# A change to a kernel

A Trainium2 kernel in Tile for eight cores. Each change is traced through the code before it is run; then its result is given, and at the end why.

## The inputs

From the reference program:

~~~python
kernel_name = 'mk_adaln_d1_jaxref_r4_db5dc2'
_drawn_inputs = setup_float32
def setup_float32(seed: int=0):
    np.random.seed(seed)
    _w = jnp.asarray
    def _L0_attn_setup():
        import jax, jax.numpy as jnp
        import numpy as np
        NEG_INF = -1e+30
        key = jax.random.key(0)
        k1, k2, k3 = jax.random.split(key, 3)
        B, S, D, H = (4, 512, 256, 16)
        dk = D // H
        x = jax.random.normal(k1, (B, S, D), dtype=jnp.float32)
        bound = 1.0 / np.sqrt(D)
        W_qkv = jax.random.uniform(k2, (3, H, dk, D), dtype=jnp.float32, minval=-bound, maxval=bound)
        W_o = jax.random.uniform(k3, (D, H * dk), dtype=jnp.float32, minval=-bound, maxval=bound)
        return {'x': x, 'W_qkv': W_qkv, 'W_o': W_o}
    _L0_attn_in = _L0_attn_setup()
    def _L0_ffn_setup():
        import jax, jax.numpy as jnp
        import numpy as np
        N_EMBD = 256
        EXPERT_SIZES = [(4, 256), (4, 512)]
        TOP_K = 2
        B, S = (1, 512)
        WIDTHS = []
        for count, size in EXPERT_SIZES:
            WIDTHS += [size] * count
        OFFSETS = np.concatenate([[0], np.cumsum(WIDTHS)]).astype(np.int64)
        E = len(WIDTHS)
        TOTAL_W = int(OFFSETS[-1])
        MAX_W = max(WIDTHS)
        def _stack_experts(w1, w2):
            W1e, W2e = ([], [])
            for e in range(E):
                off, wd = (int(OFFSETS[e]), WIDTHS[e])
                pad = MAX_W - wd
                W1e.append(jnp.pad(w1[:, off:off + wd], ((0, 0), (0, pad))))
                W2e.append(jnp.pad(w2[off:off + wd, :], ((0, pad), (0, 0))))
            return (jnp.stack(W1e), jnp.stack(W2e))
        key = jax.random.key(0)
        k1, k2, k3, k4 = jax.random.split(key, 4)
        x = jax.random.normal(k1, (B, S, N_EMBD), jnp.float32)
        router_w = jax.random.normal(k2, (E, N_EMBD), jnp.float32) * 0.02
        w1 = jax.random.truncated_normal(k3, -3.0, 3.0, (N_EMBD, TOTAL_W), jnp.float32) * 0.02
        w2 = jax.random.truncated_normal(k4, -3.0, 3.0, (TOTAL_W, N_EMBD), jnp.float32) * 0.02
        return {'x': x, 'router_w': router_w, 'w1': w1, 'w2': w2}
    _L0_ffn_in = _L0_ffn_setup()
    _L0_c = _w((lambda *s: np.random.randn(*s).astype(np.float32) * 0.05)(4, 256))
    _L0_wmod = _w((lambda *s: np.random.randn(*s).astype(np.float32) * 0.05)(256, 6 * 256) * 256 ** (-0.5))
    _d = {'L0_attn_x': _L0_attn_in['x'], 'L0_attn_W_qkv': _L0_attn_in['W_qkv'], 'L0_attn_W_o': _L0_attn_in['W_o'], 'L0_ffn_router_w': _L0_ffn_in['router_w'], 'L0_ffn_w1': _L0_ffn_in['w1'], 'L0_ffn_w2': _L0_ffn_in['w2'], 'L0_c': _L0_c, 'L0_wmod': _L0_wmod}
    _x0 = _d['L0_attn_x']
    _d['L0_attn_x'] = jax.random.normal(jax.random.fold_in(jax.random.key(0), 1), (4, 2048, 256), dtype=_x0.dtype)
    del _x0
    return _d
def setup_float32(seed=0):
    import zlib
    import numpy as np
    out = dict(_drawn_inputs(seed))
    spreads = {}
    factors = {'L0_attn_W_qkv': 8.0,
     'L0_attn_W_o': 8.0,
     'L0_ffn_router_w': 7.796,
     'L0_ffn_w1': 7.461,
     'L0_ffn_w2': 6.823,
     'L0_c': 5.581,
     'L0_wmod': 5.455}
    for name, (base, spread) in spreads.items():
        noise = np.random.default_rng([zlib.crc32(name.encode()), seed]).standard_normal(out[name].shape)
        drawn = base * np.exp(spread * noise) if base else spread * noise
        out[name] = jnp.asarray(drawn.astype(out[name].dtype))
    for name, factor in factors.items():
        out[name] = (out[name] * factor).astype(out[name].dtype)
    return out
def setup_inputs():
    return {k: jnp.asarray(v).astype(jnp.bfloat16) for k, v in setup_float32(0).items()}
~~~

## The kernel

This version passes the check below.

~~~python
import concourse.bass as bass
from concourse import mybir
from concourse.masks import make_identity
F32 = mybir.dt.float32
BF = mybir.dt.bfloat16
F16 = mybir.dt.float16
U32 = mybir.dt.uint32
ALU = mybir.AluOpType
ACT = mybir.ActivationFunctionType
AX = mybir.AxisListType
EPS = 1e-5
NCH = 4
def input_shard_spec():
    return {
        "L0_attn_x": (("core_a", "core_b"), None, None),
        "L0_c": (("core_a", "core_b"), None),
    }
def kernel(tc, ins, outs):
    nc = tc.nc
    x_in = ins["L0_attn_x"]
    wqkv = ins["L0_attn_W_qkv"]
    wo = ins["L0_attn_W_o"]
    rw = ins["L0_ffn_router_w"]
    w1 = ins["L0_ffn_w1"]
    w2 = ins["L0_ffn_w2"]
    c_in = ins["L0_c"]
    wmod = ins["L0_wmod"]
    out = outs[0]
    pid = nc.partition_id()
    par = nc.snap(pid % 2) if hasattr(nc, "snap") else pid % 2
    import contextlib
    es = contextlib.ExitStack()
    with es:
        K = es.enter_context(tc.sbuf_pool(name="const", bufs=1))
        W = es.enter_context(tc.sbuf_pool(name="work", bufs=2))
        PB = es.enter_context(tc.sbuf_pool(name="pbuf", bufs=4))
        PSE = es.enter_context(tc.psum_pool(name="pse", bufs=3))
        PSM = es.enter_context(tc.psum_pool(name="psm", bufs=3))
        PSX = es.enter_context(tc.psum_pool(name="psx", bufs=1))
        PSC = es.enter_context(tc.psum_pool(name="psc", bufs=1))
        rr = [0]
        def bank(wide=False, dt=F32):
            n = 512 if dt == F32 else 1024
            if wide:
                rr[0] += 1
                k = rr[0] % 7
                if k in (0, 2, 4):
                    t = PSE.tile([128, n], dt, name="exw", tag="exp")
                    return t[:]
                if k in (1, 3, 5):
                    t = PSM.tile([128, n], dt, name="maw", tag="max")
                    return t[:]
            t = PSX.tile([128, n], dt, name="msw", tag="misc")
            return t[:]
        nc.scalar.preload_act_table_set("natural_log_exp_and_others")
        xk = K.tile([128, 16, 256], BF, name="xk")
        xo = K.tile([128, 8, 256], BF, name="xo")
        xv = x_in[:, :, :].rearrange("b (t r two) d -> b two r t d", t=16, r=64, two=2)
        xov = x_in[:, :, :].rearrange("b (i r two) d -> b two r i d", i=8, r=128, two=2)
        wq_n = K.tile([128, 6, 256], BF, name="wq_n")
        wqv = wqkv[:, :, :, :].rearrange("q h k d -> (q h k) d").rearrange("(t p) d -> p t d", p=128)
        cT = K.tile([128, 2], BF, name="cT")
        nc.scalar.dma_start(out=cT[:], in_=c_in[0, :].rearrange("(k p) -> p k", p=128))
        wm = K.tile([128, 2, 1536], BF, name="wm")
        wmv = wmod[:, :].rearrange("(k p) n -> p k n", p=128)
        nc.scalar.dma_start(out=wm[:, :, 0:512], in_=wmv[:, :, 0:512])
        nc.scalar.dma_start(out=wq_n[:], in_=wqv)
        for c in range(NCH):
            nc.sync.dma_start(out=xk[0:64, 4 * c:4 * c + 4, :], in_=xv[0, bass.ds(par, 1), :, 4 * c:4 * c + 4, :])
            nc.sync.dma_start(out=xk[64:128, 4 * c:4 * c + 4, :], in_=xv[0, bass.ds(1 - par, 1), :, 4 * c:4 * c + 4, :])
        wo_n = K.tile([128, 2, 256], BF, name="wo_n")
        rw_n = K.tile([8, 256], BF, name="rw_n")
        w1s = K.tile([128, 2, 3072], BF, name="w1s")
        w2s = K.tile([128, 24, 256], BF, name="w2s")
        def late_loads():
            nc.sync.dma_start(out=wm[:, :, 512:1536], in_=wmv[:, :, 512:1536])
            nc.sync.dma_start(out=wo_n[:], in_=wo[:, :].rearrange("(t p) f -> p t f", p=128))
            nc.sync.dma_start(out=rw_n[:], in_=rw[:, :])
            nc.sync.dma_start(out=xo[:], in_=xov[0, bass.ds(par, 1), :, :, :])
            yield
            for k in range(2):
                nc.sync.dma_start(out=w1s[:, k, :], in_=w1[128 * k:128 * k + 128, :])
            for k in range(2):
                nc.sync.dma_start(out=w2s[:, 12 * k:12 * k + 12, :], in_=w2[1536 * k:1536 * k + 1536, :].rearrange("(k p) n -> p k n", p=128))
            yield
        ones = K.tile([128, 512], BF, name="ones")
        zz = K.tile([128, 256], BF, name="zz")
        nc.vector.memset(ones[:], 1.0)
        nc.vector.memset(zz[:], 0.0)
        idf = K.tile([128, 128], F32, name="idf")
        idb = K.tile([128, 128], BF, name="idb")
        make_identity(nc, idf[:])
        nc.gpsimd.tensor_copy(out=idb[:], in_=idf[:])
        pari = K.tile([128, 1], F32, name="pari")
        c01 = K.tile([128, 2], F32, name="c01")
        nc.vector.memset(c01[:, 0:1], 0.0)
        nc.vector.memset(c01[:, 1:2], 1.0)
        nc.vector.tensor_copy(out=pari[:], in_=c01[:, bass.ds(par, 1)])
        iot = K.tile([128, 64], F32, name="iot")
        nc.gpsimd.iota(iot[:], pattern=[[1, 64]], base=0, channel_multiplier=0, allow_small_or_imprecise_dtypes=True)
        pidx = K.tile([128, 1], F32, name="pidx")
        nc.gpsimd.iota(pidx[:], pattern=[[0, 1]], base=0, channel_multiplier=1, allow_small_or_imprecise_dtypes=True)
        hi64 = K.tile([128, 1], F32, name="hi64")
        nc.vector.tensor_scalar(out=hi64[:], in0=pidx[:], scalar1=64.0, scalar2=None, op0=ALU.is_ge)
        kpos = K.tile([128, 1], F32, name="kpos")
        t1 = K.tile([128, 1], F32, name="t1")
        nc.vector.tensor_scalar(out=t1[:], in0=hi64[:], scalar1=-2.0, scalar2=1.0, op0=ALU.mult, op1=ALU.add)
        nc.vector.tensor_tensor(out=t1[:], in0=t1[:], in1=pari[:], op=ALU.mult)
        nc.vector.tensor_scalar(out=kpos[:], in0=hi64[:], scalar1=-127.0, scalar2=None, op0=ALU.mult)
        nc.vector.tensor_tensor(out=t1[:], in0=t1[:], in1=kpos[:], op=ALU.add)
        nc.vector.tensor_scalar(out=kpos[:], in0=pidx[:], scalar1=2.0, scalar2=t1[:], op0=ALU.mult, op1=ALU.add)
        qpos = K.tile([128, 64], F32, name="qpos")
        nc.vector.tensor_scalar(out=qpos[:], in0=iot[:], scalar1=2.0, scalar2=pari[:], op0=ALU.mult, op1=ALU.add)
        m64 = K.tile([128, 64], F16, name="m64")
        nc.vector.tensor_scalar(out=m64[:], in0=qpos[:], scalar1=kpos[:], scalar2=None, op0=ALU.is_ge)
        mn64 = K.tile([128, 64], BF, name="mn64")
        nc.vector.tensor_scalar(out=mn64[:], in0=m64[:], scalar1=-1.0, scalar2=1e30, op0=ALU.add, op1=ALU.mult)
        mA = K.tile([128, 128], BF, name="mA")
        mB = K.tile([128, 128], BF, name="mB")
        nc.vector.memset(mA[:], 1.0)
        nc.vector.memset(mB[:], 0.0)
        nc.vector.tensor_copy(out=mA[:, 0:64], in_=m64[:])
        nc.vector.tensor_copy(out=mB[:, 64:128], in_=m64[:])
        mneg = K.tile([128, 2, 128], BF, name="mneg")
        for i, m in enumerate((mA, mB)):
            pt = bank(True, BF)[:, 0:128]
            nc.tensor.transpose(pt, m[:], idb[:])
            nc.vector.tensor_scalar(out=mneg[:, i, :], in0=pt, scalar1=-1.0, scalar2=1e30, op0=ALU.add, op1=ALU.mult)
        idbX = K.tile([128, 128], BF, name="idbX")
        mnegX = K.tile([128, 2, 128], BF, name="mnegX")
        mn64X = K.tile([128, 64], BF, name="mn64X")
        for dst, src in ((idbX, idb), (mnegX, mneg), (mn64X, mn64)):
            for h in range(2):
                nc.scalar.dma_start(out=dst[64 * h:64 * h + 64], in_=src[64 - 64 * h:128 - 64 * h])
        epsT = K.tile([128, 1], F32, name="epsT")
        nc.vector.memset(epsT[:], EPS)
        iot8 = K.tile([128, 8], F32, name="iot8")
        nc.gpsimd.iota(iot8[:], pattern=[[1, 8]], base=0, channel_multiplier=0, allow_small_or_imprecise_dtypes=True)
        cf = K.tile([128, 2], F32, name="cf")
        ce = K.tile([128, 2], F32, name="ce")
        nc.vector.tensor_copy(out=cf[:], in_=cT[:])
        nc.scalar.activation(ce[:], cf[:], ACT.Exp, scale=-1.0)
        nc.vector.tensor_scalar(out=ce[:], in0=ce[:], scalar1=1.0, scalar2=None, op0=ALU.add)
        nc.vector.reciprocal(out=ce[:], in_=ce[:])
        nc.vector.tensor_tensor(out=cf[:], in0=cf[:], in1=ce[:], op=ALU.mult)
        cc2 = K.tile([128, 2, 2], BF, name="cc2")
        nc.vector.tensor_copy(out=cc2[:, :, 0], in_=cf[:])
        nc.vector.tensor_tensor(out=cc2[:, :, 1], in0=cf[:], in1=cc2[:, :, 0], op=ALU.subtract)
        modp = K.tile([128, 4, 2], F32, name="modp")
        def mod_pp(a0, blks):
            pmod = bank(True)
            for a, blk in enumerate(blks):
                for dt in range(2):
                    o = 2 * (2 * a + dt)
                    for k in range(2):
                        nc.tensor.matmul(pmod[:, o:o + 2], wm[:, k, 256 * blk + 128 * dt:256 * blk + 128 * dt + 128], cc2[:, k, :], start=(k == 0), stop=(k == 1))
            pm4 = W.tile([128, 4, 2], F32, name="pm4")
            nc.vector.tensor_copy(out=pm4[:].rearrange("p a b -> p (a b)"), in_=pmod[:, 0:8])
            dst = modp[:, a0:a0 + 2, :].rearrange("p a b -> p (a b)")
            nc.vector.tensor_tensor(out=dst, in0=pm4[:, :, 0], in1=pm4[:, :, 1], op=ALU.add)
            nc.vector.tensor_scalar(out=modp[:, a0 + 1, :], in0=modp[:, a0 + 1, :], scalar1=1.0, scalar2=None, op0=ALU.add)
        mod_pp(0, (0, 1))
        gaB = K.tile([128, 256], F32, name="gaB")
        gbB = K.tile([128, 256], F32, name="gbB")
        cB = K.tile([128, 2, 2, 128], BF, name="cB")
        def mod_late():
            mod_pp(2, (3, 4))
            for k in range(2):
                for x_ in range(2):
                    nc.vector.tensor_copy(out=cB[:, k, x_, :], in_=cc2[:, k, x_:x_ + 1].to_broadcast([128, 128]))
            for g, blk in ((gaB, 2), (gbB, 5)):
                pg = bank(False)
                n = 0
                for k in range(2):
                    for x_ in range(2):
                        nc.tensor.matmul(pg[:, 0:256], cB[:, k, x_, :], wm[:, k, 256 * blk:256 * blk + 256], start=(n == 0), stop=(n == 3))
                        n += 1
                sg = W.tile([128, 256], F32, name="sg")
                nc.vector.tensor_scalar(out=sg[:], in0=pg[:, 0:256], scalar1=0.0, scalar2=2.0, op0=ALU.is_ge, op1=ALU.mult)
                nc.vector.tensor_scalar(out=sg[:], in0=sg[:], scalar1=-1.0, scalar2=None, op0=ALU.add)
                nc.vector.tensor_tensor(out=g[:], in0=pg[:, 0:256], in1=sg[:], op=ALU.mult)
                nc.vector.tensor_scalar(out=g[:], in0=g[:], scalar1=0.25, scalar2=None, op0=ALU.max)
                nc.gpsimd.tensor_tensor(out=g[:], in0=g[:], in1=sg[:], op=ALU.mult)
                yield
        wT = [[K.tile([128, 2, 128], BF, name=f"wT{i}{t}") for t in range(2)] for i in range(2)]
        wvT = K.tile([128, 2, 256], BF, name="wvT")
        for t in (2, 3, 0, 1, 4, 5):
            for d in range(2):
                pt = bank(True, BF)[:, 0:128]
                nc.tensor.transpose(pt, wq_n[:, t, 128 * d:128 * d + 128], idb[:])
                if t < 4:
                    for tt in range(2):
                        nc.vector.tensor_copy(out=wT[t // 2][tt][:, d, :].rearrange("p (j r a) -> p j r a", j=2, a=4)[:, :, :, 2 * (t % 2):2 * (t % 2) + 2],
                                              in_=pt.rearrange("p (a t j r) -> p t j r a", a=2, t=2, j=2)[:, tt])
                else:
                    nc.vector.tensor_copy(out=wvT[:, d, 128 * (t - 4):128 * (t - 4) + 128], in_=pt)
        wop = K.tile([128, 2, 16, 32], BF, name="wop")
        woT = K.tile([128, 4, 256], BF, name="woT")
        rwT = K.tile([128, 2, 8], F32, name="rwT")
        def w_late():
            nc.gpsimd.memset(wop[:], 0.0)
            for t in range(2):
                src = wo_n[:, t, :].rearrange("p (h k) -> p h k", h=16)
                nc.gpsimd.tensor_copy(out=wop[:, t, :, 0:16], in_=src)
                nc.gpsimd.tensor_copy(out=wop[:, t, :, 16:31], in_=src[:, :, 0:15])
            for g in range(4):
                for t in range(2):
                    pt = bank(False, BF)[:, 0:128]
                    nc.tensor.transpose(pt, wop[:, t, 4 * g:4 * g + 4, :].rearrange("p h k -> p (h k)"), idb[:])
                    nc.vector.tensor_copy(out=woT[:, g, 128 * t:128 * t + 128], in_=pt)
            for d in range(2):
                pt = bank(False, BF)[:, 0:128]
                nc.tensor.transpose(pt[:, 0:8], rw_n[:, 128 * d:128 * d + 128], idb[0:8, 0:8])
                nc.vector.tensor_copy(out=rwT[:, d, :], in_=pt[:, 0:8])
                yield
        K64 = [K.tile([128, 8, 512], BF, name=f"K64_{c}") for c in range(NCH)]
        VT = [K.tile([128, 4, 16, 32], F16, name=f"VT{c}") for c in range(NCH)]
        QB = [K.tile([128, 8, 256], BF, name=f"QB{i}") for i in range(2)]
        for c in range(2):
            for j in range(2):
                nc.gpsimd.dma_start(out=QB[c][64 * j + 48:64 * j + 64, :, :], in_=zz[:])
        for c in range(NCH):
            for j in range(2):
                (nc.scalar if c == 0 else nc.gpsimd).dma_start(out=K64[c][64 * j + 48:64 * j + 64, :, :], in_=ones[:])
            nc.gpsimd.memset(VT[c][:, :, :, 31:32], 1.0)
        def ln_stats(xt_list, n):
            st = W.tile([128, n, 6], F32, name=f"st{n}", tag=f"st{n}")
            mv = W.tile([128, n, 2], F32, name=f"mv{n}", tag=f"mv{n}")
            rs = W.tile([128, n], F32, name=f"rs{n}", tag=f"rs{n}")
            nb = W.tile([128, n], F32, name=f"nb{n}", tag=f"nb{n}")
            for i, xt in enumerate(xt_list):
                nc.vector.bn_stats(out=st[:, i, :], in_=xt)
                nc.vector.bn_aggr(out=mv[:, i, :], in_=st[:, i, :])
            nc.scalar.activation(rs[:], mv[:, :, 1], ACT.Ln, bias=epsT[:])
            nc.scalar.activation(rs[:], rs[:], ACT.Exp, scale=-0.5)
            nc.vector.tensor_tensor(out=nb[:], in0=mv[:, :, 0], in1=rs[:], op=ALU.mult)
            nc.vector.tensor_scalar(out=nb[:], in0=nb[:], scalar1=-1.0, scalar2=None, op0=ALU.mult)
            return rs, nb
        Q64s = {}
        res = {}
        def prep(c):
            wide = c == 0
            rs, nb = ln_stats([xk[:, 4 * c + t, :] for t in range(4)], 4)
            xh = K.tile([128, 4, 256], F32, name="xh")
            for t in range(4):
                (nc.vector if c == 0 else nc.gpsimd).tensor_scalar(out=xh[:, t, :], in0=xk[:, 4 * c + t, :], scalar1=rs[:, t:t + 1], scalar2=nb[:, t:t + 1], op0=ALU.mult, op1=ALU.add)
            yield
            hf = K.tile([128, 2, 512], F32, name="hf")
            hh = W.tile([128, 2, 512], BF, name="hh")
            hl = W.tile([128, 2, 512], BF, name="hl")
            for d in range(2):
                pt = bank(wide)
                for t in range(4):
                    nc.tensor.transpose(pt[:, 128 * t:128 * t + 128], xh[:, t, 128 * d:128 * d + 128], idf[:])
                nc.scalar.activation(hf[:, d, :], pt, ACT.Identity, scale=modp[:, 1, d:d + 1], bias=modp[:, 0, d:d + 1])
                if c == 0:
                    nc.scalar.activation(hh[:, d, :], pt, ACT.Identity, scale=modp[:, 1, d:d + 1], bias=modp[:, 0, d:d + 1])
                else:
                    nc.gpsimd.tensor_copy(out=hh[:, d, :], in_=hf[:, d, :])
                (nc.vector if c == 0 else nc.gpsimd).tensor_tensor(out=hl[:, d, :], in0=hf[:, d, :], in1=hh[:, d, :], op=ALU.subtract)
                yield
            if not wide:
                yield
                yield
            Q64 = QB[c % 2]
            Q64s[c] = Q64
            if c >= 2:
                for j in range(2):
                    nc.sync.dma_start(out=Q64[64 * j + 48:64 * j + 49, :, :], in_=zz[0:8, :])
            kd = W.tile([128, 2, 2, 512], BF, name="kd")
            qd = W.tile([128, 2, 2, 256], BF, name="qd")
            for t in range(2):
                pk = bank(wide)
                n = 0
                for d in range(2):
                    for src in (hh, hl):
                        nc.tensor.matmul(pk, wT[1][t][:, d, :], src[:, d, :], start=(n == 0), stop=(n == 3))
                        n += 1
                nc.scalar.copy(kd[:, t, 0, :], pk)
                nc.vector.tensor_tensor(out=kd[:, t, 1, :], in0=pk, in1=kd[:, t, 0, :], op=ALU.subtract)
                yield
                pq = bank(wide)
                n = 0
                for d in range(2):
                    for src in (hh, hl):
                        rhs = src[:, d, :].rearrange("p (t r) -> p t r", t=4)[:, :, 0:64]
                        nc.tensor.matmul(pq[:, 0:256], wT[0][t][:, d, :], rhs, start=(n == 0), stop=(n == 3))
                        n += 1
                nc.scalar.copy(qd[:, t, 0, :], pq[:, 0:256])
                nc.vector.tensor_tensor(out=qd[:, t, 1, :], in0=pq[:, 0:256], in1=qd[:, t, 0, :], op=ALU.subtract)
                yield
            for j in range(2):
                for s, hl_ in enumerate((0, 0, 1)):
                    dst = K64[c][64 * j + 16 * s:64 * j + 16 * s + 16, :, :]
                    nc.sync.dma_start(out=dst, in_=kd[64 * j:64 * j + 64, :, hl_, :])
                for s, hl_ in enumerate((0, 1, 0)):
                    dst = Q64[64 * j + 16 * s:64 * j + 16 * s + 16, :, :]
                    (nc.scalar if c == 0 else nc.sync).dma_start(out=dst, in_=qd[64 * j:64 * j + 64, :, hl_, :])
            for t in range(4):
                pv = bank(wide)
                n = 0
                for d in range(2):
                    for src in (hh, hl):
                        nc.tensor.matmul(pv[:, 0:256], src[:, d, 128 * t:128 * t + 128], wvT[:, d, :], start=(n == 0), stop=(n == 3))
                        n += 1
                pvv = pv[:, 0:256].rearrange("p (h k) -> p h k", h=16)
                nc.scalar.copy(VT[c][:, t, :, 0:16], pvv)
                nc.vector.tensor_tensor(out=VT[c][:, t, :, 16:31], in0=pvv[:, :, 0:15], in1=VT[c][:, t, :, 0:15], op=ALU.subtract)
                yield
        def rm_final(c, g, mxp):
            Q64 = Q64s[c]
            mn = W.tile([128, 8], BF, name="mn")
            nc.vector.tensor_reduce(out=mn[:], in_=mxp[:, :, 0:c + 1], axis=AX.X, op=ALU.max, negate=True)
            yield
            pt = bank(False, BF)
            for tl in range(2):
                nc.tensor.transpose(pt[0:4, 128 * tl:128 * tl + 128], mn[:, 4 * tl:4 * tl + 4], idb[:])
            mT = W.tile([4, 256], BF, name="mT")
            nc.scalar.copy(mT[:], pt[0:4, 0:256])
            for j in range(2):
                nc.sync.dma_start(out=Q64[64 * j + 48:64 * j + 49, 2 * g:2 * g + 2, :], in_=mT[2 * j:2 * j + 2, :])
        pend = [None]
        def flush():
            if pend[0] is not None:
                try:
                    next(pend[0])
                except StopIteration:
                    pend[0] = None
        def rowmax(c, g):
            Q64 = Q64s[c]
            nblk = c + 1
            mxp = W.tile([128, 8, 4], F32, name="mxp")
            k = 0
            for b in range(nblk):
                diag = b == nblk - 1
                for tl in range(2):
                    n = 256 * (tl + 1) if diag else 512
                    for hq in range(2):
                        hp = 2 * g + hq
                        pms = []
                        for j in range(2):
                            pms.append(PSM.tile([128, 512], F32, name=f"pmx{j}", tag="max"))
                        if diag:
                            for ps in range(2):
                                for j in range(2):
                                    sl = slice(64 * j, 64 * j + 64)
                                    ii, mm = (idb, mneg) if ps == j else (idbX, mnegX)
                                    if ps == 0:
                                        nc.tensor.matmul(pms[j][:, n - 256:n], ii[sl, :], mm[sl].rearrange("p a b -> p (a b)"), start=True, stop=False, tile_position=(64 * j, 0), skip_group_check=True)
                                    else:
                                        nc.tensor.matmul(pms[j][:, n - 128:n], ii[sl, :], mm[sl, 1, :], start=False, stop=False, tile_position=(64 * j, 0), skip_group_check=True)
                        for j in range(2):
                            sl = slice(64 * j, 64 * j + 64)
                            nc.tensor.matmul(pms[j][:, 0:n], Q64[sl, hp, 128 * tl:128 * tl + 128], K64[b][sl, hp, 0:n], start=not diag, stop=True, tile_position=(64 * j, 0), skip_group_check=True)
                        for j in range(2):
                            col = 4 * tl + 2 * j + hq
                            nc.vector.tensor_reduce(out=mxp[:, col, b:b + 1], in_=pms[j][:, 0:n], axis=AX.X, op=ALU.max)
                        k += 1
                        if k == 3:
                            flush()
                            flush()
                        yield
            flush()
            flush()
            pend[0] = rm_final(c, g, mxp)
            flush()
            yield
        def attn_unit(c, g, kt):
            Q64 = Q64s[c]
            ck, kk = kt // 4, kt % 4
            diag = kt >= 4 * c
            q0 = 64 * (kt - 4 * c) if diag else 0
            P = PB.tile([128, 2, 2, 256], F16, name="P")
            pe = [PSE.tile([128, 2, 256], F32, name=f"pexp{j}", tag="exp") for j in range(2)]
            if diag:
                for ps in range(2):
                    for j in range(2):
                        sl = slice(64 * j, 64 * j + 64)
                        ii, mm = (idb, mn64) if ps == j else (idbX, mn64X)
                        nc.tensor.matmul(pe[j][:, :, q0:q0 + 64], ii[sl, :], mm[sl, :].unsqueeze(1).to_broadcast([64, 2, 64]), start=(ps == 0), stop=False, tile_position=(64 * j, 0), skip_group_check=True)
            for hq in range(2):
                for j in range(2):
                    sl = slice(64 * j, 64 * j + 64)
                    nc.tensor.matmul(pe[j][:, hq, q0:256], K64[ck][sl, 2 * g + hq, 128 * kk:128 * kk + 128], Q64[sl, 2 * g + hq, q0:256],
                                     start=not diag, stop=True, tile_position=(64 * j, 0), skip_group_check=True)
            for j in range(2):
                nc.scalar.activation(P[:, j, :, q0:256], pe[j][:, :, q0:256], ACT.Exp, scale=0.25)
            return P
        pcs = {}
        def pv_unit(c, g, kt, P):
            ck, kk = kt // 4, kt % 4
            diag = kt >= 4 * c
            q0 = 64 * (kt - 4 * c) if diag else 0
            nkt = 4 * c + 4
            if kt == 0:
                pcs[0] = PSC.tile([128, 256], F32, name="pctx", tag="ctx")
            pc = pcs[0]
            for hq in range(2):
                for j in range(2):
                    hh2 = 2 * hq + j
                    nc.tensor.matmul(pc[32 * hh2:32 * hh2 + 32, q0:256], VT[ck][:, kk, 4 * g + hh2, :], P[:, j, hq, q0:256],
                                     start=(kt == 0), stop=(kt == nkt - 1), tile_position=(0, 32 * hh2), skip_group_check=True)
            if kt == nkt - 1:
                if g == 0:
                    res[c] = ([W.tile([128, 256], BF, name=f"chi{i}") for i in range(4)], [W.tile([128, 256], BF, name=f"clo{i}") for i in range(4)])
                chi, clo = res[c]
                cs = W.tile([128, 256], F32, name="cs")
                nc.scalar.copy(cs[:], pc[:])
                sh = W.tile([128, 256], F32, name="sh")
                nc.vector.stream_shuffle(out=sh[:], in_=cs[:], mask=[31] * 32)
                nc.scalar.activation(sh[:], sh[:], ACT.Ln)
                nc.scalar.activation(sh[:], sh[:], ACT.Exp, scale=-1.0)
                last = c == NCH - 1 and g == 3
                eng = nc.vector if last else nc.gpsimd
                eng.tensor_tensor(out=cs[:], in0=cs[:], in1=sh[:], op=ALU.mult)
                eng.tensor_copy(out=chi[g][:], in_=cs[:])
                eng.tensor_tensor(out=clo[g][:], in0=cs[:], in1=chi[g][:], op=ALU.subtract)
        prev = []
        def drain():
            while prev:
                pv_unit(*prev.pop(0))
        def attn(c, g):
            for kt in range(4 * c + 4):
                P = attn_unit(c, g, kt)
                yield
                if kt % 2 == 0:
                    drain()
                prev.append((c, g, kt, P))
                yield
        def post(c):
            wide = c == NCH - 1
            chi, clo = res[c]
            x1 = W.tile([128, 2, 256], F32, name="x1")
            comb = W.tile([128, 2, 8], F32, name="comb")
            if not wide:
                for _ in range(3):
                    yield
            po = bank(wide)
            for tl in range(2):
                n = 0
                for g in range(4):
                    for src in (chi, clo):
                        nc.tensor.matmul(po[:, 256 * tl:256 * tl + 256], src[g][:, 128 * tl:128 * tl + 128], woT[:, g, :], start=(n == 0), stop=(n == 7))
                        n += 1
                yield
            for tl in range(2):
                nc.vector.tensor_tensor(out=x1[:, tl, :], in0=po[:, 256 * tl:256 * tl + 256], in1=gaB[:], op=ALU.mult)
                (nc.vector if wide else nc.gpsimd).tensor_tensor(out=x1[:, tl, :], in0=x1[:, tl, :], in1=xo[:, 2 * c + tl, :], op=ALU.add)
            rs2, nb2 = ln_stats([x1[:, tl, :] for tl in range(2)], 2)
            xh2 = W.tile([128, 2, 256], F32, name="xh2")
            for tl in range(2):
                (nc.vector if wide else nc.gpsimd).tensor_scalar(out=xh2[:, tl, :], in0=x1[:, tl, :], scalar1=rs2[:, tl:tl + 1], scalar2=nb2[:, tl:tl + 1], op0=ALU.mult, op1=ALU.add)
            if not wide:
                for _ in range(4):
                    yield
            h2 = W.tile([128, 2, 256], F32, name="h2")
            h2b = W.tile([128, 2, 256], BF, name="h2b")
            for d in range(2):
                pt = bank(wide)
                for tl in range(2):
                    nc.tensor.transpose(pt[:, 128 * tl:128 * tl + 128], xh2[:, tl, 128 * d:128 * d + 128], idf[:])
                nc.scalar.activation(h2[:, d, :], pt[:, 0:256], ACT.Identity, scale=modp[:, 3, d:d + 1], bias=modp[:, 2, d:d + 1])
            (nc.vector if wide else nc.gpsimd).tensor_copy(out=h2b[:], in_=h2[:])
            yield
            if not wide:
                yield
            prb = bank(wide)
            for tl in range(2):
                pr = prb[:, 8 * tl:8 * tl + 8]
                for d in range(2):
                    nc.tensor.matmul(pr[:, 0:8], h2[:, d, 128 * tl:128 * tl + 128], rwT[:, d, :], start=(d == 0), stop=(d == 1))
                pb = W.tile([128, 8], F32, name="pb")
                nc.scalar.activation(pb[:], pr[:, 0:8], ACT.Exp, scale=-1.0)
                nc.vector.tensor_scalar(out=pb[:], in0=pb[:], scalar1=1.0, scalar2=None, op0=ALU.add)
                nc.vector.reciprocal(out=pb[:], in_=pb[:])
                m8 = W.tile([128, 8], F32, name="m8")
                i8 = W.tile([128, 8], U32, name="i8")
                nc.vector.max_with_indices(out_max=m8[:], out_indices=i8[:], in_=pb[:])
                i8f = W.tile([128, 8], F32, name="i8f")
                nc.vector.tensor_copy(out=i8f[:], in_=i8[:])
                den = W.tile([128, 1], F32, name="den")
                nc.vector.tensor_scalar(out=den[:], in0=m8[:, 0:1], scalar1=m8[:, 1:2], scalar2=1e-20, op0=ALU.add, op1=ALU.add)
                nc.vector.reciprocal(out=den[:], in_=den[:])
                w2t = W.tile([128, 2], F32, name="w2t")
                nc.vector.tensor_scalar(out=w2t[:], in0=m8[:, 0:2], scalar1=den[:], scalar2=None, op0=ALU.mult)
                c2 = W.tile([128, 8], F32, name="c2")
                nc.vector.tensor_scalar(out=c2[:], in0=iot8[:], scalar1=i8f[:, 0:1], scalar2=w2t[:, 0:1], op0=ALU.is_equal, op1=ALU.mult)
                nc.vector.tensor_scalar(out=comb[:, tl, :], in0=iot8[:], scalar1=i8f[:, 1:2], scalar2=w2t[:, 1:2], op0=ALU.is_equal, op1=ALU.mult)
                nc.vector.tensor_tensor(out=comb[:, tl, :], in0=comb[:, tl, :], in1=c2[:], op=ALU.add)
            acc = W.tile([128, 2, 256], F32, name="acc")
            offs = [0, 2, 4, 6, 8, 12, 16, 20]
            nms = [2, 2, 2, 2, 4, 4, 4, 4]
            Hs = {}
            def up(e):
                Hs[e] = W.tile([128, 4, 256], BF, name="H")
                for mm in range(0, nms[e], 2):
                    ph = bank(wide)
                    for m in range(2):
                        for d in range(2):
                            col = 128 * (offs[e] + mm + m)
                            nc.tensor.matmul(ph[:, 256 * m:256 * m + 256], w1s[:, d, col:col + 128], h2b[:, d, :], start=(d == 0), stop=(d == 1))
                    R = W.tile([128, 512], BF, name="R")
                    nc.scalar.activation(R[:], ph, ACT.Relu)
                    (nc.vector if wide else nc.gpsimd).tensor_tensor(out=Hs[e][:, mm:mm + 2, :].rearrange("p a b -> p (a b)"), in0=R[:], in1=R[:], op=ALU.mult)
                    yield
            def down(e):
                py = bank(wide)
                for tl in range(2):
                    for m in range(nms[e]):
                        nc.tensor.matmul(py[:, 256 * tl:256 * tl + 256], Hs[e][:, m, 128 * tl:128 * tl + 128], w2s[:, offs[e] + m, :], start=(m == 0), stop=(m == nms[e] - 1))
                for tl in range(2):
                    if e == 0:
                        nc.vector.tensor_scalar(out=acc[:, tl, :], in0=py[:, 256 * tl:256 * tl + 256], scalar1=comb[:, tl, e:e + 1], scalar2=None, op0=ALU.mult)
                    else:
                        nc.vector.scalar_tensor_tensor(out=acc[:, tl, :], in0=py[:, 256 * tl:256 * tl + 256], scalar=comb[:, tl, e:e + 1], in1=acc[:, tl, :], op0=ALU.mult, op1=ALU.add)
                yield
            yield from up(0)
            for e in range(8):
                if e < 7:
                    yield from up(e + 1)
                else:
                    yield
                yield from down(e)
            ob = W.tile([128, 2, 256], BF, name="ob")
            for tl in range(2):
                eo = nc.vector if wide else nc.gpsimd
                eo.tensor_tensor(out=acc[:, tl, :], in0=acc[:, tl, :], in1=gbB[:], op=ALU.mult)
                eo.tensor_tensor(out=ob[:, tl, :], in0=acc[:, tl, :], in1=x1[:, tl, :], op=ALU.add)
            ev = K.tile([128, 8, 2, 256], BF, name="ev", tag="ev")
            with tc.collective(replica_groups=[list(range(8))], shared_outs=[ev[:]], sems=1) as cc:
                (recv,) = cc.sems
                cc.remote_dma_broadcast_einops(ev[:].rearrange("p r a d -> p r (a d)"), ob[:].rearrange("p a d -> p (a d)"), remote_sem=recv, repeat="R p f -> S p R f")
                cc.wait_inc(recv, 16, acquire=[ev[:]])
            ov = out[:, :, :].rearrange("b (i r two) d -> b two r i d", i=8, r=128, two=2)
            for r in range(8):
                eng = nc.scalar if wide and r % 2 else nc.sync
                eng.dma_start(out=ov[r // 2, r % 2, :, 2 * c:2 * c + 2, :], in_=ev[:, r, :, :])
            yield
        def run(*gens):
            live = [[g, n, 0] for g, n in gens]
            while live:
                live.sort(key=lambda e: e[2] / e[1])
                e = live[0]
                try:
                    next(e[0])
                    e[2] += 1
                except StopIteration:
                    live.remove(e)
        def chain(*gens):
            for g in gens:
                yield from g
        def take(g, k):
            for _ in range(k):
                try:
                    next(g)
                except StopIteration:
                    return
                yield
        NU = 4 * NCH
        def rm(u):
            return rowmax(u // 4, u % 4), 4 * (u // 4 + 1) + 1
        def at(u):
            return attn(u // 4, u % 4), 8 * (u // 4 + 1)
        run((prep(0), 1))
        run((chain(rm(0)[0], rm(1)[0]), 10), (prep(1), 13), (late_loads(), 2))
        late = chain(w_late(), mod_late())
        side = {0: [(late, 20)]}
        preps = {c: prep(c) for c in range(2, NCH)}
        posts = {c: post(c) for c in range(NCH)}
        p2, p3, o0, o1, o2 = preps[2], preps[3], posts[0], posts[1], posts[2]
        plan = {4: [(p2, 7)], 5: [(p2, 20)], 6: [(o0, 8)], 7: [(o0, 8)], 8: [(p3, 7), (o0, 3)], 9: [(p3, 20), (o0, 4)],
                10: [(o0, 40)], 11: [(o1, 14)], 12: [(o1, 14)], 13: [(o1, 40), (o2, 8)], 14: [(o2, 14)], 15: [(o2, 40)]}
        side.update(plan)
        with tc.manual_schedule(engines={mybir.EngineType.PE}):
            for u in range(NU):
                gens = [at(u)]
                if u + 2 < NU:
                    gens.append(rm(u + 2))
                else:
                    flush()
                    flush()
                for g, n in side.get(u, []):
                    gens.append((take(g, n), min(n, 12)))
                run(*gens)
            drain()
        run((posts[NCH - 1], 1))
~~~

## The check

Each version is built for the chip and then run in the instruction-level simulator with its race detector on. The run must end, and the outputs must be finite and agree with the reference within bounds. A version can fail by a data race, a semaphore race, a deadlock, NaN or inf, wrong values, a read of memory that it has not written, or a refusal by the build. The simulator fills memory that was never written with NaN and refuses most reads of bytes that still belong to an earlier tile. Tile gives a tile its slot at its first write; tiles of one tag take their slots in the order in which the code first writes them, while other ready work may be reordered; a deadlock over slots is found when the kernel is built.

## Change 1, to the kernel above

~~~diff
--- before.py
+++ after.py
@@ -65,24 +65,26 @@
         wmv = wmod[:, :].rearrange("(k p) n -> p k n", p=128)
         nc.scalar.dma_start(out=wm[:, :, 0:512], in_=wmv[:, :, 0:512])
         nc.scalar.dma_start(out=wq_n[:], in_=wqv)
-        for c in range(NCH):
+        def load_x(c):
             nc.sync.dma_start(out=xk[0:64, 4 * c:4 * c + 4, :], in_=xv[0, bass.ds(par, 1), :, 4 * c:4 * c + 4, :])
             nc.sync.dma_start(out=xk[64:128, 4 * c:4 * c + 4, :], in_=xv[0, bass.ds(1 - par, 1), :, 4 * c:4 * c + 4, :])
+        load_x(0)
         wo_n = K.tile([128, 2, 256], BF, name="wo_n")
         rw_n = K.tile([8, 256], BF, name="rw_n")
         w1s = K.tile([128, 2, 3072], BF, name="w1s")
         w2s = K.tile([128, 24, 256], BF, name="w2s")
+        nc.sync.dma_start(out=wm[:, :, 512:1536], in_=wmv[:, :, 512:1536])
+        nc.sync.dma_start(out=wo_n[:], in_=wo[:, :].rearrange("(t p) f -> p t f", p=128))
+        nc.sync.dma_start(out=rw_n[:], in_=rw[:, :])
+        load_x(1)
         def late_loads():
-            nc.sync.dma_start(out=wm[:, :, 512:1536], in_=wmv[:, :, 512:1536])
-            nc.sync.dma_start(out=wo_n[:], in_=wo[:, :].rearrange("(t p) f -> p t f", p=128))
-            nc.sync.dma_start(out=rw_n[:], in_=rw[:, :])
+            load_x(2)
+            load_x(3)
             nc.sync.dma_start(out=xo[:], in_=xov[0, bass.ds(par, 1), :, :, :])
-            yield
             for k in range(2):
                 nc.sync.dma_start(out=w1s[:, k, :], in_=w1[128 * k:128 * k + 128, :])
             for k in range(2):
                 nc.sync.dma_start(out=w2s[:, 12 * k:12 * k + 12, :], in_=w2[1536 * k:1536 * k + 1536, :].rearrange("(k p) n -> p k n", p=128))
-            yield
         ones = K.tile([128, 512], BF, name="ones")
         zz = K.tile([128, 256], BF, name="zz")
         nc.vector.memset(ones[:], 1.0)
@@ -131,7 +133,7 @@
         mn64X = K.tile([128, 64], BF, name="mn64X")
         for dst, src in ((idbX, idb), (mnegX, mneg), (mn64X, mn64)):
             for h in range(2):
-                nc.scalar.dma_start(out=dst[64 * h:64 * h + 64], in_=src[64 - 64 * h:128 - 64 * h])
+                nc.gpsimd.dma_start(out=dst[64 * h:64 * h + 64], in_=src[64 - 64 * h:128 - 64 * h])
         epsT = K.tile([128, 1], F32, name="epsT")
         nc.vector.memset(epsT[:], EPS)
         iot8 = K.tile([128, 8], F32, name="iot8")
@@ -169,7 +171,7 @@
                 for x_ in range(2):
                     nc.vector.tensor_copy(out=cB[:, k, x_, :], in_=cc2[:, k, x_:x_ + 1].to_broadcast([128, 128]))
             for g, blk in ((gaB, 2), (gbB, 5)):
-                pg = bank(False)
+                pg = bank(True)
                 n = 0
                 for k in range(2):
                     for x_ in range(2):
@@ -205,11 +207,11 @@
                 nc.gpsimd.tensor_copy(out=wop[:, t, :, 16:31], in_=src[:, :, 0:15])
             for g in range(4):
                 for t in range(2):
-                    pt = bank(False, BF)[:, 0:128]
+                    pt = bank(True, BF)[:, 0:128]
                     nc.tensor.transpose(pt, wop[:, t, 4 * g:4 * g + 4, :].rearrange("p h k -> p (h k)"), idb[:])
                     nc.vector.tensor_copy(out=woT[:, g, 128 * t:128 * t + 128], in_=pt)
             for d in range(2):
-                pt = bank(False, BF)[:, 0:128]
+                pt = bank(True, BF)[:, 0:128]
                 nc.tensor.transpose(pt[:, 0:8], rw_n[:, 128 * d:128 * d + 128], idb[0:8, 0:8])
                 nc.vector.tensor_copy(out=rwT[:, d, :], in_=pt[:, 0:8])
                 yield
@@ -221,7 +223,7 @@
                 nc.gpsimd.dma_start(out=QB[c][64 * j + 48:64 * j + 64, :, :], in_=zz[:])
         for c in range(NCH):
             for j in range(2):
-                (nc.scalar if c == 0 else nc.gpsimd).dma_start(out=K64[c][64 * j + 48:64 * j + 64, :, :], in_=ones[:])
+                nc.gpsimd.dma_start(out=K64[c][64 * j + 48:64 * j + 64, :, :], in_=ones[:])
             nc.gpsimd.memset(VT[c][:, :, :, 31:32], 1.0)
         def ln_stats(xt_list, n):
             st = W.tile([128, n, 6], F32, name=f"st{n}", tag=f"st{n}")
@@ -252,7 +254,10 @@
                 pt = bank(wide)
                 for t in range(4):
                     nc.tensor.transpose(pt[:, 128 * t:128 * t + 128], xh[:, t, 128 * d:128 * d + 128], idf[:])
-                nc.scalar.activation(hf[:, d, :], pt, ACT.Identity, scale=modp[:, 1, d:d + 1], bias=modp[:, 0, d:d + 1])
+                if c == 0 and d == 1:
+                    nc.vector.tensor_scalar(out=hf[:, d, :], in0=pt, scalar1=modp[:, 1, d:d + 1], scalar2=modp[:, 0, d:d + 1], op0=ALU.mult, op1=ALU.add)
+                else:
+                    nc.scalar.activation(hf[:, d, :], pt, ACT.Identity, scale=modp[:, 1, d:d + 1], bias=modp[:, 0, d:d + 1])
                 if c == 0:
                     nc.scalar.activation(hh[:, d, :], pt, ACT.Identity, scale=modp[:, 1, d:d + 1], bias=modp[:, 0, d:d + 1])
                 else:
@@ -295,7 +300,7 @@
                     nc.sync.dma_start(out=dst, in_=kd[64 * j:64 * j + 64, :, hl_, :])
                 for s, hl_ in enumerate((0, 1, 0)):
                     dst = Q64[64 * j + 16 * s:64 * j + 16 * s + 16, :, :]
-                    (nc.scalar if c == 0 else nc.sync).dma_start(out=dst, in_=qd[64 * j:64 * j + 64, :, hl_, :])
+                    (nc.gpsimd if c == 0 else nc.sync).dma_start(out=dst, in_=qd[64 * j:64 * j + 64, :, hl_, :])
             for t in range(4):
                 pv = bank(wide)
                 n = 0
@@ -354,9 +359,17 @@
                             nc.tensor.matmul(pms[j][:, 0:n], Q64[sl, hp, 128 * tl:128 * tl + 128], K64[b][sl, hp, 0:n], start=not diag, stop=True, tile_position=(64 * j, 0), skip_group_check=True)
                         for j in range(2):
                             col = 4 * tl + 2 * j + hq
-                            nc.vector.tensor_reduce(out=mxp[:, col, b:b + 1], in_=pms[j][:, 0:n], axis=AX.X, op=ALU.max)
+                            if not diag and hq == 1 and j == 1:
+                                mb = PB.tile([128, 512], BF, name="mb")
+                                nc.scalar.copy(mb[:], pms[j][:])
+                                f1 = W.tile([128, 256], BF, name="f1")
+                                nc.gpsimd.tensor_tensor(out=f1[:], in0=mb[:, 0:256], in1=mb[:, 256:512], op=ALU.max)
+                                nc.gpsimd.tensor_tensor(out=f1[:, 0:128], in0=f1[:, 0:128], in1=f1[:, 128:256], op=ALU.max)
+                                nc.vector.tensor_reduce(out=mxp[:, col, b:b + 1], in_=f1[:, 0:128], axis=AX.X, op=ALU.max)
+                            else:
+                                nc.vector.tensor_reduce(out=mxp[:, col, b:b + 1], in_=pms[j][:, 0:n], axis=AX.X, op=ALU.max)
                         k += 1
-                        if k == 3:
+                        if k == 2:
                             flush()
                             flush()
                         yield
@@ -508,11 +521,15 @@
                 for tl in range(2):
                     for m in range(nms[e]):
                         nc.tensor.matmul(py[:, 256 * tl:256 * tl + 256], Hs[e][:, m, 128 * tl:128 * tl + 128], w2s[:, offs[e] + m, :], start=(m == 0), stop=(m == nms[e] - 1))
+                ys = py
+                if c < 2:
+                    ys = W.tile([128, 512], F32, name="ys")
+                    nc.scalar.copy(ys[:], py)
                 for tl in range(2):
                     if e == 0:
-                        nc.vector.tensor_scalar(out=acc[:, tl, :], in0=py[:, 256 * tl:256 * tl + 256], scalar1=comb[:, tl, e:e + 1], scalar2=None, op0=ALU.mult)
+                        nc.vector.tensor_scalar(out=acc[:, tl, :], in0=ys[:, 256 * tl:256 * tl + 256], scalar1=comb[:, tl, e:e + 1], scalar2=None, op0=ALU.mult)
                     else:
-                        nc.vector.scalar_tensor_tensor(out=acc[:, tl, :], in0=py[:, 256 * tl:256 * tl + 256], scalar=comb[:, tl, e:e + 1], in1=acc[:, tl, :], op0=ALU.mult, op1=ALU.add)
+                        nc.vector.scalar_tensor_tensor(out=acc[:, tl, :], in0=ys[:, 256 * tl:256 * tl + 256], scalar=comb[:, tl, e:e + 1], in1=acc[:, tl, :], op0=ALU.mult, op1=ALU.add)
                 yield
             yield from up(0)
             for e in range(8):
@@ -561,26 +578,41 @@
             return rowmax(u // 4, u % 4), 4 * (u // 4 + 1) + 1
         def at(u):
             return attn(u // 4, u % 4), 8 * (u // 4 + 1)
-        run((prep(0), 1))
-        run((chain(rm(0)[0], rm(1)[0]), 10), (prep(1), 13), (late_loads(), 2))
-        late = chain(w_late(), mod_late())
-        side = {0: [(late, 20)]}
+        for _ in prep(0):
+            pass
+        late_loads()
+        for _ in chain(w_late(), mod_late()):
+            pass
+        side = {}
         preps = {c: prep(c) for c in range(2, NCH)}
         posts = {c: post(c) for c in range(NCH)}
         p2, p3, o0, o1, o2 = preps[2], preps[3], posts[0], posts[1], posts[2]
         plan = {4: [(p2, 7)], 5: [(p2, 20)], 6: [(o0, 8)], 7: [(o0, 8)], 8: [(p3, 7), (o0, 3)], 9: [(p3, 20), (o0, 4)],
                 10: [(o0, 40)], 11: [(o1, 14)], 12: [(o1, 14)], 13: [(o1, 40), (o2, 8)], 14: [(o2, 14)], 15: [(o2, 40)]}
         side.update(plan)
+        rms = [rm(u) for u in range(NU)]
         with tc.manual_schedule(engines={mybir.EngineType.PE}):
+            run((chain(rms[0][0], take(rms[1][0], 2)), 7), (prep(1), 13))
             for u in range(NU):
                 gens = [at(u)]
+                ms, n = [], 0
+                if u + 1 < NU:
+                    ms.append(rms[u + 1][0])
+                    n += rms[u + 1][1] - rms[u + 1][1] // 2
                 if u + 2 < NU:
-                    gens.append(rm(u + 2))
+                    h = rms[u + 2][1] // 2
+                    ms.append(take(rms[u + 2][0], h))
+                    n += h
+                if ms:
+                    gens.append((chain(*ms), n))
                 else:
                     flush()
                     flush()
                 for g, n in side.get(u, []):
                     gens.append((take(g, n), min(n, 12)))
                 run(*gens)
+                if u + 2 >= NU:
+                    flush()
+                    flush()
             drain()
         run((posts[NCH - 1], 1))
~~~

### Trace

1. The diff, hunk by hunk.
 - Loads: `load_x(c)` replaces the loop over `xk`. The rest of `wm`, `wo_n`, `rw_n` and chunk 1 are loaded at the top. `late_loads()` loses both yields and takes chunks 2 and 3, `xo`, `w1s`, `w2s`.
 - Queues: the `idbX`/`mnegX`/`mn64X` copies, the `K64[0]` ones rows and chunk 0's `Q64` writes move to gpsimd.
 - Banks: `mod_late` and `w_late` use `bank(True)` (tags "exp"/"max", with "misc" on one call in seven) instead of "misc" alone.
 - `prep`: for c=0, d=1, `hf` is made by VectorE from PSUM.
 - `rowmax`: new `mb` ([128,512] BF, pool PB, bufs=4) and `f1` ([128,256] BF, pool W, bufs=2). The flush moves from `k == 3` to `k == 2`.
 - `down`: for c<2, new `ys` ([128,512] F32, pool W, bufs=2).
 - Driver: `prep(0)` and the late weights run straight through. Each rowmax from `rms[2]` on is split over two units, and `prep(1)` moves inside the manual PE schedule.

2. Loads. With no `yield` left, `late_loads()` is a plain function, so the bare call does issue its DMAs. `xk` chunk 0 and 1 are loaded before `prep(0)` and `prep(1)`; chunks 2 and 3 before units 4 and 8. `wo_n` and `rw_n` are written before `w_late`, and `wm[:, :, 512:1536]` before `mod_late`. Every new read has an earlier writer under its own name, and Tile draws the semaphores. Closed.

3. Queue moves. GpSimd issues plain SBUF-to-SBUF copies with the dtype unchanged, BF to BF. That is legal for the software descriptor path. Closed.

4. `prep` on VectorE: `in0=pt` is the only PSUM tensor, and both scalars are [128,1] F32 slices of `modp`. The Trainium skill's PSUM page allows one PSUM tensor input and does not count pointer scalars. Result `pt*scale+bias`, as before. Closed.

5. `rowmax` values. The branch needs `not diag`, where n is 512 and the matmul wrote `pms[j][:, 0:512]`; so `scalar.copy(mb[:], pms[j][:])` reads only written bytes. The fold is 512 to 256 to 128, then a reduce. GpSimd touches `mb` and `f1`, both SBUF. The in-place fold reads and writes the same elements 0:128. Rounding to BF is monotone and `mn` is BF anyway, so the max is unchanged. Closed.

6. Does `rm_final(u)` always come before `at(u)`? Row 48 of `Q64` is written there.
 - Before the loop: `rms[0]` ends and sets `pend`; `take(rms[1][0], 2)` makes two trips, and the second has k=2, so it flushes. Unit 0 is covered.
 - Unit 6: m is 5 trips of `rms[7]` (9 minus 4 already taken), then 6 of `rms[8]`; the flush comes on the second of those. Unit 7 is covered.
 - Unit 14: `rms[15]` ends and no further rowmax follows; the added `if u + 2 >= NU` flushes after `run`. Unit 15 is covered.
 The smallest half is 5//2=2, exactly enough. Closed.

7. Does `prep` precede the first rowmax of its chunk? `rms[4]` starts at unit 2 after `prep(1)`. `rms[8]` starts at unit 6, and `prep(2)` has 13 yields against 7+20 by unit 5. `rms[12]` starts at unit 10, after 7+20 for `p3`. Closed.

8. Can the fixed PE order deadlock on "misc" (bufs=1)? `post` yields between the two `tl` groups of `po`, so a transpose of `rm_final` between them would wait on a slot that needs a later PE instruction.
 - Unit 6: o0 has weight 8, so its groups run at 3/8=0.375 and 4/8=0.5. The m weight is 5+6=11; the flush is index 6, at 0.545. It falls after the second group. The VectorE reads of `po` follow in code (at 0.625), but they do not depend on that transpose and VectorE is not manually scheduled.
 - Unit 11: o1 has weight 12, groups at 0.25 and 0.333; the flush is index 10 of 17, 0.588.
 - Unit 13: o2 groups at 0.375 and 0.5; the flush is 0.588. o1 has 5 trips left, ending at 4/12=0.333.
 No PE cycle from this. `prep(1)` uses each "misc" bank inside one trip. Closed.

9. `down`: `py` is wholly written (two 256-wide halves) before `scalar.copy(ys[:], py)`; the later reads are SBUF. Values are unchanged. Closed.

10. Space: the change adds 4×1024 (`mb`) + 2×512 (`f1`) + 2×2048 (`ys`) = 9216 bytes per partition. Does that fit? A full sum, tiles padded to 32 bytes.
 Pool K (bufs=1):
 - `xk` 8192, `xo` 4096, `wq_n` 3072, `cT` 32, `wm` 6144: 21536.
 - `wo_n` 1024, `rw_n` 512, `w1s` 12288, `w2s` 12288: 47648.
 - `ones` 1024, `zz` 512, `idf` 512, `idb` 256: 49952.
 - six [128,1]/[128,2] tiles 192, `iot` 256, `qpos` 256, `m64` 128, `mn64` 128, `mA` 256, `mB` 256, `mneg` 512: 51936.
 - `idbX`, `mnegX`, `mn64X` 896; `epsT`, `iot8`, `cf`, `ce`, `cc2`, `modp` 192: 53024.
 - `gaB`, `gbB`, `cB` 3072; `wT` 2048; `wvT` 1024; `wop` 2048; `woT` 2048; `rwT` 64: 63328.
 - `K64` 32768, `VT` 16384, `QB` 8192: 120672.
 - `xh` 4096, `hf` 4096, `ev` 8192: 137056.

11. Pool W, one buffer each: `pm4` 32, `sg` 1024; the `ln_stats` tiles 192 and 160; `hh`, `hl` 4096; `kd` 4096; `qd` 2048; `mn`, `mT`, `mxp` 672; `chi`, `clo` 4096; `cs`, `sh` 2048; `x1` 2048, `comb` 64, `xh2` 2048, `h2` 2048, `h2b` 1024; seven router tiles 224; `acc` 2048, `H` 2048, `R` 1024, `ob` 1024. That is 32064. With `f1` 512 and `ys` 2048 it is 34624, and two buffers make 69248.
 Pool PB: `P` 2048 + `mb` 1024 = 3072, times four = 12288.
 Total after: 137056 + 69248 + 12288 = 218592 bytes. Total before: 209376.

12. The limit. The Trainium skill's SBUF page gives 224 KiB active per partition on trn2, less 16 KiB of DMA-descriptor scratch, about 208 KiB usable. The passing kernel fits with about 3,500 to spare, so it already sits close under that line. The changed kernel exceeds it by about 5,800. Could tiles share? All three SBUF pools are entered on one `ExitStack` and stay open to the end. The new tiles carry names of their own, so they share no existing slot. Nothing is removed from any SBUF pool. The excess is larger than any padding in the sum: no slot is counted above its size rounded up to 32 bytes. Unless the scratch is not reserved here, the pools do not fit.

13. Weighing. Orders, values, PSUM slots and operand rules all close. Space does not: the three new tiles add 9216 bytes where about 3,500 are free. That is met while the kernel is built, on every schedule, before any instruction runs. The remaining doubt is the exact size of the reserve. Forecast: the build refuses the kernel for lack of SBUF.

Verdict before the run: the build refuses it (chance of passing: 14 in 100).

### Result

The version was refused by the build.

~~~text
AssertionError: tensor_tensor on nc.gpsimd: max with in0 dt.bfloat16, in1 dt.bfloat16 and out dt.bfloat16 has no Pool-engine datapath: with a floating-point out the Pool engine runs only pow, or add, subtract and mult on floating-point inputs (neuron-cc: NCC_IBIR766 "the Pool engine only supports pow/add/subtract/mult for float TensorTensor", or NCC_IXCG966 / NCC_IXCG083 when in0 is a 32- or 64-bit integer); use nc.vector.tensor_tensor
~~~

## Trying a fix

The message refuses a `tensor_tensor` with `max` on `nc.gpsimd` whose inputs and output are bfloat16: with a float output the Pool engine runs only pow, add, subtract and mult. Change 1 added two such lines in `rowmax`, the folds into `f1`; step 5 looked only at where `mb` and `f1` lie. No other printed GpSimd `tensor_tensor` uses `max`. The repair has to run both folds on VectorE, as the message advises, keeping the ScalarE copy and the fold. Steps 10 to 12 add a likely second refusal: 209376 + 9216 = 218592 bytes per partition against about 212,800. So the folds go in place in `mb`, dropping `f1`, and `mb` and `ys` take one slot each in pool `K`. Both are written and last read within one trip.

~~~diff
--- before.py
+++ after.py
@@ -361,10 +361,9 @@
                             col = 4 * tl + 2 * j + hq
                             if not diag and hq == 1 and j == 1:
-                                mb = PB.tile([128, 512], BF, name="mb")
+                                mb = K.tile([128, 512], BF, name="mb")
                                 nc.scalar.copy(mb[:], pms[j][:])
-                                f1 = W.tile([128, 256], BF, name="f1")
-                                nc.gpsimd.tensor_tensor(out=f1[:], in0=mb[:, 0:256], in1=mb[:, 256:512], op=ALU.max)
-                                nc.gpsimd.tensor_tensor(out=f1[:, 0:128], in0=f1[:, 0:128], in1=f1[:, 128:256], op=ALU.max)
-                                nc.vector.tensor_reduce(out=mxp[:, col, b:b + 1], in_=f1[:, 0:128], axis=AX.X, op=ALU.max)
+                                nc.vector.tensor_tensor(out=mb[:, 0:256], in0=mb[:, 0:256], in1=mb[:, 256:512], op=ALU.max)
+                                nc.vector.tensor_tensor(out=mb[:, 0:128], in0=mb[:, 0:128], in1=mb[:, 128:256], op=ALU.max)
+                                nc.vector.tensor_reduce(out=mxp[:, col, b:b + 1], in_=mb[:, 0:128], axis=AX.X, op=ALU.max)
                             else:
                                 nc.vector.tensor_reduce(out=mxp[:, col, b:b + 1], in_=pms[j][:, 0:n], axis=AX.X, op=ALU.max)
@@ -524,5 +523,5 @@
                 ys = py
                 if c < 2:
-                    ys = W.tile([128, 512], F32, name="ys")
+                    ys = K.tile([128, 512], F32, name="ys")
                     nc.scalar.copy(ys[:], py)
                 for tl in range(2):
~~~

VectorE takes the bfloat16 `max`, and each fold overwrites only elements it reads at the same place. The new tiles now add 1024 + 2048 = 3072 bytes, for a total of 212448, about 400 under the limit of about 212,800. One slot for `mb` and one for `ys` adds waits, but each release needs only earlier code. What remains is the thin space margin and the rearranged PE order around "misc", never yet run; a pass is more likely than not. Chance of passing: 77 in 100.

The patched version passed the check.

The run confirms that both folds are accepted with `nc.vector` and that the outputs agree; the patched version was not run on a chip. The patch cures the fault. It gives up GpSimd's share of the row maximum, the second `ys` slot and three of four `mb` slots. The moves to pool `K` and the loss of `f1` were not run alone, so the likely second refusal is not proven.

## Why change 1 failed

The rule comes from the message: what a Pool `tensor_tensor` may do depends on the ALU op together with the dtypes, and placing the operands in SBUF does not make a float max legal. The assertion fires as the first fold is added, at the first non-diagonal block with `hq == 1 and j == 1`. Before the change, `rowmax` took its maximum only by `nc.vector.tensor_reduce`, and every `tensor_tensor` that the kernel gave to GpSimd was a mult, an add or a subtract.

On a chip. The build refuses this version, so no program exists and nothing reaches a chip.

The trace in hindsight. The build did refuse, but the trace reached that by a wrong cause: SBUF space, steps 10 to 13. Step 5 is false in its "Closed": after "GpSimd touches `mb` and `f1`, both SBUF" the op itself was not tested. Step 13 is false in "operand rules all close", for the same reason. The space forecast stays untested, because the assertion names an instruction and not memory. The patched version stays about 400 bytes under the trace's limit by its own sum, so its pass does not show whether the larger pools would have fitted.

To carry over. When a change puts `tensor_tensor` on `nc.gpsimd`, check the ALU op together with the dtypes, not only that the operands lie in SBUF: with a floating-point output, max is refused.
